# A change to a kernel

A Trainium2 kernel in raw Bass. Each change is traced through the code before it is run; then its result is given, and at the end why.

## The inputs

From the reference program:

~~~python
kernel_name = 'mk_decoder_postln_d2_seqx_r8_d99d10'
~~~

The reference program's inputs, by name, type and shape:

~~~text
x: float32 [64, 128, 128]
ctx_1024: float32 [64, 77, 128]
fside_BxSxS2_0: float32 [64, 128, 77]
mask_BxSxS2_ik1: int32 [64, 128, 77]
L0_attn_fw_Win: float32 [128, 512]
L0_attn_fw_convw: float32 [256, 4]
L0_attn_fw_convb: float32 [256]
L0_attn_fw_Wx: float32 [256, 40]
L0_attn_fw_Wdt: float32 [8, 256]
L0_attn_fw_bdt: float32 [256]
L0_attn_fw_Alog: float32 [256, 16]
L0_attn_fw_D: float32 [256]
L0_attn_fw_Wout: float32 [256, 128]
L0_attn_bw_Win: float32 [128, 512]
L0_attn_bw_convw: float32 [256, 4]
L0_attn_bw_convb: float32 [256]
L0_attn_bw_Wx: float32 [256, 40]
L0_attn_bw_Wdt: float32 [8, 256]
L0_attn_bw_bdt: float32 [256]
L0_attn_bw_Alog: float32 [256, 16]
L0_attn_bw_D: float32 [256]
L0_attn_bw_Wout: float32 [256, 128]
L0_attn_fwn_w: float32 [128]
L0_attn_fwn_b: float32 [128]
L0_attn_fin_w: float32 [128]
L0_attn_fin_b: float32 [128]
L0_attn_ff_W1: float32 [128, 256]
L0_attn_ff_b1: float32 [256]
L0_attn_ff_W2: float32 [256, 128]
L0_attn_ff_b2: float32 [128]
L0_xattn_wq_k: float32 [128, 128]
L0_xattn_wq_b: float32 [128]
L0_xattn_wk_k: float32 [128, 128]
L0_xattn_wk_b: float32 [128]
L0_xattn_wv_k: float32 [128, 128]
L0_xattn_wv_b: float32 [128]
L0_xattn_wo_k: float32 [128, 128]
L0_xattn_wo_b: float32 [128]
L0_ffn_ln1_g: float32 [128]
L0_ffn_ln1_b: float32 [128]
L0_ffn_ln2_g: float32 [128]
L0_ffn_ln2_b: float32 [128]
L0_ffn_wq: float32 [128, 128]
L0_ffn_bq: float32 [128]
L0_ffn_wk: float32 [128, 128]
L0_ffn_bk: float32 [128]
L0_ffn_wv: float32 [128, 128]
L0_ffn_bv: float32 [128]
L0_ffn_wo: float32 [128, 128]
L0_ffn_bo: float32 [128]
L0_ffn_gate_w: float32 [128, 8]
L0_ffn_gate_b: float32 [8]
L0_ffn_w1: float32 [8, 128, 512]
L0_ffn_b1: float32 [8, 512]
L0_ffn_w2: float32 [8, 512, 128]
L0_ffn_b2: float32 [8, 128]
L1_attn_Wq: float32 [128, 128]
L1_attn_Wk: float32 [128, 128]
L1_attn_Wv: float32 [128, 128]
L1_attn_Wo: float32 [128, 128]
L1_attn_qn_w: float32 [8]
L1_attn_kn_w: float32 [8]
L1_xattn_wq_w: float32 [128, 128]
L1_xattn_wq_b: float32 [128]
L1_xattn_wk_w: float32 [128, 128]
L1_xattn_wk_b: float32 [128]
L1_xattn_wv_w: float32 [128, 128]
L1_xattn_wv_b: float32 [128]
L1_xattn_wo_w: float32 [128, 128]
L1_xattn_wo_b: float32 [128]
L1_ffn_clip_x: float32 [1]
L1_ffn_clip_down: float32 [1]
L1_ffn_w_gate: float32 [352, 128]
L1_ffn_w_up: float32 [352, 128]
L1_ffn_w_down: float32 [128, 352]
~~~

## The kernel

This version passes the check below. Parts that the changes do not touch are left out, as marked.

~~~python
from contextlib import ExitStack
import numpy as np
import concourse.bass as bass
from concourse import mybir
F32 = mybir.dt.float32
BF16 = mybir.dt.bfloat16
I32 = mybir.dt.int32
ALU = mybir.AluOpType
ACT = mybir.ActivationFunctionType
AX = mybir.AxisListType
P = 128
B, S, D = 64, 128, 128
S2 = 77
H, DH = 16, 8
GB = 4
NG = B // GB
GT = GB * S
# ... lines 18 to 21 left out
        self.sem, self.per = sem, per
    def at(self, t, j=0):
        v = t * self.per + j
        return max(v, 0) if isinstance(v, int) else v
class Chain:
    def __init__(self, sem):
        self.sem, self.base, self.n = sem, 0, 0
    def start(self, base):
        self.base, self.n = base, 0
    def next(self):
        self.n += 1
        return self.base + self.n
def looped(eng, sem, turns, per, prologue, body, tail):
    chain = Chain(sem)
    prologue(eng, chain)
    base = chain.n
    chain.start(base)
    body(eng, chain, 0)
    base += chain.n
    with eng.Fori(1, turns - 1) as i:
        chain.start((i - 1) * per + base)
        body(eng, chain, i)
    assert chain.n == per, chain.n
    base += (turns - 2) * per
    chain.start(base)
    body(eng, chain, turns - 1)
    chain.start(base + chain.n)
    tail(eng, chain)
def attention(nc, const, banks, tag, x_in, x_out, wq, wk, wv, wo, scale, bq=None, bk=None, bv=None, bo=None,
              ctx=None, mask=None, gate=None, ln=None, rms=None, normed=True):
    sk = S if ctx is None else S2
    kt = GB * sk
    PARTS = 3
# ... lines 55 to 66 stand in the diff
        slot = {"x": -8, "qt": -7, "kt": -6, "qn": -3, "kn": -2, "v": 3}
        later = {"v": 1, "high": 0, "middle": 1, "squares": 0, "root": 1, "norm": 2}
    elif ln is not None:
        slot, later = {"x": -5, "q": -4, "k": -3, "v": 3}, {"v": 3, "high": 1, "middle": 2}
    else:
        slot, later = {"x": -7, "q": -5, "c": -4, "k": -3, "v": 3}, {"v": 3, "high": 1, "middle": 2}
    out_at = 3 if ctx is None else 2
    uses = sorted(slot, key=lambda u: slot[u])
    NU = len(uses)
    nu = {u: n for n, u in enumerate(uses)}
    Q, K = ("qn", "kn") if rms else ("q", "k")
    part_slot = (slot[Q], slot[K])
    LOADS = 1 + (ctx is not None) + (mask is not None)
    def due(z, now, i, l, last):
        g = 2 * i + l + (1 if z >= 0 else 2)
        return now == z % 16 and not (last and g >= NG), g, (1 - l if z >= 0 else l)
    with ExitStack() as st:
        def sb(name, shape, dt=F32):
            return st.enter_context(nc.sbuf_tensor(f"{tag}_{name}", shape, dt))
        def sem(name, per=1):
            return Count(nc.alloc_semaphore(f"{tag}_{name}"), per)
        dram_q = nc.dram_tensor(f"{tag}_q_parts", (2, PARTS, P, GT), BF16, kind="Internal").ap()
# ... lines 89 to 96 left out
        cx = sb("cx", [P, GB, D]) if ctx is not None else None
# ... lines 98 to 100 left out
        gp = sb("gp", [P, 2, GB, S2]) if gate is not None else None
        xn = sb("xn", [P, GB, D]) if ln is not None else None
        xT = sb("xT", [P, GT])
        cT = sb("cT", [P, kt]) if ctx is not None else xT
        qf = sb("qf", [P, 2, GT])
        qr = sb("qr", [P, 2, GT])
        qp = sb("qp", [P, 2, PARTS, GT], BF16)
        qtok = sb("qtok", [P, 2, GB, D]) if rms else None
        sq = sb("sq", [P, 2, GB * D]) if rms else None
        ms = sb("ms", [P, 3, 2, GB * H]) if rms else None
        eps = sb("eps", [P, 1]) if rms else None
        Qs = sb("Qs", [P, 2, H, GT], BF16)
        Ks = sb("Ks", [P, 2, H, kt], BF16)
        vS = sb("vS", [P, 2, GB, D])
        vB = sb("vB", [P, 2, H, VT])
        sm = sb("sm", [P, 2, H, S2]) if mask is not None else None
        den = sb("den", [P, 8, H]) if gate is not None else None
        nm = sb("nm", [P, 2, 3, H])
        nmp = sb("nmp", [P, 2, PARTS, H], BF16)
        nmT = sb("nmT", [P, 2, S], BF16)
        pT = sb("pT", [P, 2, H, S])
        ou = sb("ou", [P, 2, S])
        rden = sb("rden", [P, H])
        on = sb("on", [P, D])
        oT = sb("oT", [P, S])
        r = sb("r", [P, 2, D])
        stat = sb("stat", [P, 2, 8])
        var = sb("var", [P, 2, 2])
        lst = sb("lst", [P, GB, 8]) if ln is not None else None
        lvar = sb("lvar", [P, 2, GB]) if ln is not None else None
        s_w = sem("weights"); s_setup = sem("setup"); s_zero = sem("zeroed"); s_xp = sem("x_loaded"); s_xr = [sem(f"residual_loaded{l}", 16) for l in range(2)]
        s_xpfree = sem("x_used"); s_pb = sem("proj_written", NU); s_pf = sem("proj_evacuated", NU)
        s_hi = sem("hi_ready", 2); s_r1 = sem("rest1_ready", 2)
        s_mid = sem("mid_ready", 2); s_lo = sem("lo_ready", 2)
        s_ps = sem("parts_stored", 16 * (PARTS + 1)); s_stk = [sem(f"stack_loaded{l}", 16 * FILLS) for l in range(2)]
# ... lines 136 to 142 stand in the diff
        s_ot = sem("out_turned"); s_on = sem("out_normed"); s_o2 = sem("out_turned_back"); s_oT = sem("oT")
        s_y = sem("y"); s_r = sem("residual"); s_v = sem("var"); s_pw = sem("pow"); s_xo = sem("x_done") if normed else s_r
        s_xb = sem("residual_biased"); s_store = sem("stored"); s_bq = sem("q_bias_scaled"); s_dve = nc.alloc_semaphore(f"{tag}_dve_done")
        s_pool = nc.alloc_semaphore(f"{tag}_pool_chain")
        s_step = nc.alloc_semaphore(f"{tag}_passed")
        s_use = s_st if gate is None else s_S
# ... lines 149 to 155 stand in the diff
        o_g = x_out.rearrange("(g b) t d -> g t b d", b=GB)
# ... lines 157 to 162 stand in the diff
        def _(sp):
            n = 0
            def load_w(dst, src):
                sp.dma_start(dst, src).then_inc(s_w.sem, 16)
            for j, t in enumerate((wq, wk, wv, wo)):
                load_w(w[:, j, :], t)
            for j, t in enumerate((bq, bk)):
                if t is not None:
                    load_w(bqk[:, j:j + 1], t.rearrange("(d a) -> d a", a=1))
            if rms:
                for j, t in enumerate(rms):
                    load_w(bqk[:, j:j + 1], t)
            if bv is not None:
                load_w(bvb[:], bv.rearrange("(a d) -> a d", a=1).to_broadcast([P, D]))
# ... lines 177 to 181 left out
            def load_x(g, par):
# ... lines 183 to 185 left out
                if ctx is not None:
                    sp.dma_start(cx[0:S2], ctx.rearrange("(g b) t d -> g t b d", b=GB)[g]).then_inc(s_xp.sem, 16)
                if mask is not None:
                    sp.dma_start(mi[:], mask.rearrange("(g b) t d -> g t b d", b=GB)[g]).then_inc(s_xp.sem, 16)
            def load_gate(g, par):
                if gate is not None:
                    sp.wait_ge(s_pg.sem, s_pg.at((g - 1) * GB))
                    sp.sem_inc(s_step, 1)
                    sp.dma_start(gp[:, par], gate.rearrange("(g b) t d -> g t b d", b=GB)[g]).then_inc(s_gp[par].sem, 16)
            def save_parts(g, par):
                def save(dst, src):
                    sp.dma_start(dst.rearrange("a p t -> p a t"), src).then_inc(s_ps.sem, 16)
                sp.wait_ge(s_lo.sem, s_lo.at(g, 1))
                save(dram_q[par], qp[:, 0])
                sp.wait_ge(s_lo.sem, s_lo.at(g, 2))
                at = 0
                for part, times in enumerate(K_TIMES):
                    save(dram_k[par, at:at + times], qp[:, 1, part:part + 1, 0:kt].to_broadcast([P, times, kt]))
                    at += times
            def fill_stack(g, par):
                def fill(stack_rows, parts):
                    sp.dma_start(stack_rows.rearrange("p h t -> p (h t)"),
                                 parts.rearrange("a (d h) t -> (a d) (h t)", d=DH)).then_inc(s_stk[par].sem, 16)
                sp.wait_ge(s_ps.sem, s_ps.at(g + 1))
# ... lines 210 to 215 stand in the diff
                sp.wait_ge(s_store.sem, s_store.at((g - 1) * 16))
                sp.sem_inc(s_step, 1)
                sp.dma_start(xr[:, par], x_g[g]).then_inc(s_xr[par].sem, 16)
            def store(g, par):
                sp.wait_ge(s_xo.sem, s_xo.at((g + 1) * GB))
                sp.sem_inc(s_step, 1)
                sp.dma_start(o_g[g], xr[:, par]).then_inc(s_store.sem, 16)
            def turn(i, first=False, last=False):
                for l in range(2):
                    g = 2 * i + l
                    if not last:
                        load_x(g + 2, l)
                    if not (last and l):
                        save_parts(g + 1, 1 - l)
# ... lines 230 to 239 left out
            sp.wait_ge(s_zero.sem, NZ)
# ... lines 241 to 249 left out
        def _(pe):
# ... lines 251 to 255 left out
            def prep(u, g, par):
                use(g, u)
                if u == "x":
# ... lines 259 to 262 left out
                    for b in range(GB):
                        src = xn[:, b, :] if ln is not None else xp[:, par, b, :]
                        ins = pe.transpose(bankP[:, b * S:(b + 1) * S], src, ident[:])
                if u == "c":
                    for b in range(GB):
                        ins = pe.transpose(bankP[:, b * S2:(b + 1) * S2], cx[0:S2, b, :], ident[0:S2, 0:S2])
# ... lines 269 to 276 left out
                if u in ("qn", "kn"):
                    t = 0 if u == "qn" else 1
                    pe.wait_ge(s_qn.sem, s_qn.at(g, t + 1))
                    for b in range(GB):
                        ins = pe.transpose(bankP[:, b * S:(b + 1) * S], qtok[:, t, b, :], ident[:])
                if u == "v":
                    for b in range(GB):
                        ins = pe.matmul(bankP[0:sk, b * D:(b + 1) * D], cT[:, b * sk:(b + 1) * sk], w[:, 2, :],
                                        start=True, stop=True)
                done(ins)
            def scores(i, lb, c):
                b, l, q = 8 * i + lb, lb // GB, lb % GB
                if c == 0 and q == 0:
                    pe.wait_ge(s_stk[l].sem, s_stk[l].at(i + 1))
                    if mask is not None:
                        pe.wait_ge(s_neg.sem, s_neg.at(2 * i + l + 1))
                pe.wait_ge(s_read.sem, s_read.at(b, c + 1 - 2))
                if mask is not None:
                    o = bankS[c % 2][:, 0:4 * sk].rearrange("p (h k) -> p h k", h=4)
                    for part in range(2):
                        pe.matmul(o, hide[:, part, :], hidden[:, l, q, :].unsqueeze(1).to_broadcast([P, 4, S2]),
                                  start=(part == 0), stop=False)
                for h in range(4):
                    hh = 4 * c + h
                    ins = pe.matmul(bankS[c % 2][:, h * sk:(h + 1) * sk], Qs[:, l, hh, q * S:(q + 1) * S],
                                    Ks[:, l, hh, q * sk:(q + 1) * sk], start=(mask is None), stop=(mask is None or h == 3))
                ins.then_inc(s_S.sem, 1)
            def turn_max(b, lb):
                pe.wait_ge(s_nmp.sem, s_nmp.at(b + 1))
                pe.wait_ge(s_r.sem, s_r.at(b - 3))
# ... lines 307 to 322 stand in the diff
                pe.wait_ge(s_ev.sem, s_ev.at(b, c + 1 - 2))
                for h in range(4):
                    ins = pe.transpose(bankT[c % 2][0:sk, h * S:(h + 1) * S], sm[:, lb % 2, 4 * c + h, :], ident[:])
                ins.then_inc(s_tw.sem, 1)
            def values(b, lb, c):
                if c == 0:
                    pe.wait_ge(s_ou.sem, s_ou.at(b))
                    pe.wait_ge(s_vb.sem, s_vb.at(b + 1))
                if gate is not None:
                    pe.wait_ge(s_ev.sem, s_ev.at(b, c + 1))
                else:
                    pe.wait_ge(s_e.sem, s_e.at(b, c + 1))
                half = c // 2
                for j in range(4):
# ... lines 337 to 339 left out
            def turn_out(b):
# ... lines 341 to 343 left out
                for half in range(2):
                    ins = pe.transpose(bankY[:, half * VW:(half + 1) * VW], ou[:, half, :], ident[:])
                ins.then_inc(s_ot.sem, 1)
            def turn_back(b):
                pe.wait_ge(s_on.sem, s_on.at(b + 1))
                pe.transpose(bankY[:, 0:S], on[:], ident[:]).then_inc(s_o2.sem, 1)
            def out(b):
                pe.wait_ge(s_oT.sem, s_oT.at(b + 1))
                pe.wait_ge(s_r.sem, s_r.at(b))
                if gate is None:
                    pe.wait_ge(s_nmT.sem, s_nmT.at(min(b + 4, B) if isinstance(b, int) else b + 4))
                pe.matmul(bankM[:, 0:D], oT[:], w[:, 3, :], start=True, stop=True).then_inc(s_y.sem, 1)
            def step(i, lb, c, live):
                b = 8 * i + lb
                if live(0):
                    scores(i, lb, c)
# ... lines 360 to 372 stand in the diff
                    turn_out(b - 3)
                if c == out_at and live(4):
                    out(b - 4)
                if c == 3 and live(3):
                    turn_back(b - 3)
            def slots(i, lb, c, last):
                for u in uses:
                    now, g, par = due(slot[u], 4 * (lb % GB) + c, i, lb // GB, last)
                    if now:
                        prep(u, g, par)
            def turn(i, first=False, last=False):
                for lb in range(8):
                    for c in range(4):
                        step(i, lb, c, lambda k: not (first and lb < k))
# ... lines 387 to 391 left out
            pe.wait_ge(s_zero.sem, NZ)
# ... lines 393 to 402 left out
        def _(act):
# ... lines 404 to 410 left out
            def prep(u, g, par):
# ... lines 412 to 422 left out
                if u in ("q", "k", "qn", "kn"):
# ... lines 424 to 426 left out
                    k = {"scale": scale} if t == 0 else {}
                    if rms:
                        k = {"scale": bqk[:, t:t + 1]}
                    elif bias is not None:
                        k["bias"] = bqk[:, t:t + 1]
                    evac(g, u, qf[:, t, 0:n], bankP[:, 0:n], **k)
            def root(g):
                act.wait_ge(s_ms.sem, s_ms.at(g + 1))
                act.wait_ge(s_qn.sem, s_qn.at(g))
                act.activation(ms[:, 1], ms[:, 0], ACT.Sqrt, scale=1.0 / DH, bias=eps[:]).then_inc(s_rt.sem, 1)
            def exp(b, lm, c):
                p = lm % 2
                act.wait_ge(s_pv.sem, s_pv.at(b - 2, c + 1))
# ... lines 440 to 445 stand in the diff
                if c == 0:
                    act.wait_ge(s_tw.sem, s_tw.at(b - 1))
                    act.sem_inc(s_step, 1)
                for h in range(4 * c, 4 * c + 4):
                    ins = act.activation(sm[:, lm % 2, h, :], bankS[c % 2][:, (h - 4 * c) * S2:(h - 4 * c + 1) * S2], ACT.Exp, bias=nm[:, lm % 2, 0, h:h + 1],
                                         accum_out=den[:, lm, h:h + 1])
                ins.then_inc(s_e.sem, 1)
            def step(i, lb, c, live):
                b = 8 * i + lb
                if c == 0 and live(3):
                    act.wait_ge(s_pv.sem, s_pv.at(b - 3 + 1))
                    act.wait_ge(s_ot.sem, s_ot.at(b - 3))
                    act.activation(ou[:].rearrange("p a t -> p (a t)"), bankO[:, 0:2 * S], ACT.Copy).then_inc(s_ou.sem, 1)
                if gate is not None:
                    if c == 0 and live(1):
                        exp_rows(b - 1, (lb - 1) % 8, 3)
# ... lines 462 to 475 stand in the diff
                    if u != "v" and now:
                        prep(u, g, par)
                if rms:
                    now, g, par = due(slot["kt"] + later["root"], 4 * (lb % GB) + c, i, lb // GB, last)
                    if now:
                        root(g)
            def turn(i, first=False, last=False):
                for lb in range(8):
                    for c in range(4):
                        step(i, lb, c, lambda k: not (first and lb < k))
                        slots(i, lb, c, last)
            for g in range(2):
                for u in uses:
                    if rms and u == "qn":
                        root(g)
                    if u != "v" and (g == 0 or slot[u] < 0):
                        prep(u, g, g)
            turn(0, first=True)
            with act.Fori(1, TURNS - 1) as i:
                turn(i)
            turn(TURNS - 1, last=True)
            for k in range(TAIL):
                for c in range(4):
# ... lines 499 to 507 stand in the diff
            dve.wait_ge(s_setup.sem, 1)
            def front_stats(v, ch, g, par):
                v.wait_ge(s_xp.sem, (g + 1) * 16 * LOADS)
                v.wait_ge(s_xn.sem, s_xn.at(g))
                for b in range(GB):
                    ins = v.bn_stats(lst[:, b, 0:6], xp[:, par, b, :])
                ins.then_inc(ch.sem, 1)
                v.wait_ge(ch.sem, ch.next())
                v.sem_inc(s_step, 1)
                for b in range(GB):
                    ins = v.bn_aggr(lst[:, b, 6:8], lst[:, b, 0:6])
                ins.then_inc(ch.sem, 1)
                v.wait_ge(ch.sem, ch.next())
# ... lines 521 to 538 left out
            def squares(v, ch, g, t):
                v.wait_ge(s_sq.sem, s_sq.at(g, t + 1))
                v.wait_ge(s_rt.sem, s_rt.at(g))
                v.tensor_reduce(ms[:, 0, t, :].rearrange("p (b h) -> p b h", h=H),
                                sq[:, t, :].rearrange("p (b d h) -> p b h d", d=DH, h=H), AX.X, ALU.add).then_inc(s_ms.sem, 1)
            def rms_norm(v, ch, g):
# ... lines 545 to 547 left out
                for t in range(2):
                    v.wait_ge(s_pf.sem, s_pf.at(g, nu["qt" if t == 0 else "kt"] + 1))
                    q4 = qtok[:, t].rearrange("p b (d h) -> p b d h", d=DH)
                    v.tensor_tensor(q4, q4, ms[:, 2, t, :].rearrange("p (b h) -> p b h", h=H).unsqueeze(2).to_broadcast([P, GB, DH, H]), ALU.mult).then_inc(s_qn.sem, 1)
# ... lines 552 to 560 left out
            def value_rows(v, ch, g, par):
                v.wait_ge(s_pb.sem, s_pb.at(g, nu["v"] + 1))
                v.wait_ge(s_vb.sem, s_vb.at((g - 1) * GB))
                src = bankP[0:sk, :].rearrange("p (b d) -> p b d", b=GB)
                if bv is not None:
                    ins = v.tensor_tensor(vS[0:sk, par], src, bvb[0:sk, :].unsqueeze(1).to_broadcast([sk, GB, D]), ALU.add)
                else:
                    ins = v.tensor_copy(vS[0:sk, par], src)
# ... lines 569 to 582 left out
            def maximum(v, ch, b, lb, c):
                l, q, p = lb // GB, lb % GB, lb % 2
                v.wait_ge(s_S.sem, s_S.at(b, c + 1))
                if c == 0 and gate is None:
                    v.wait_ge(s_T.sem, s_T.at(b - 1))
                src = bankS[c % 2][:, 0:4 * sk].rearrange("p (h k) -> p h k", h=4)
                ready = s_Sf if mask is None else s_mx
                v.tensor_reduce(nm[:, p, 0, 4 * c:4 * c + 4], src, AX.X, ALU.max, negate=True).then_inc(ready.sem, 1)
            def split_maxima(v, ch, b, lb):
                p = lb % 2
                v.wait_ge(s_Sf.sem, s_Sf.at(b, 4))
                v.tensor_copy(nmp[:, p, 0, :], nm[:, p, 0, :]).then_inc(ch.sem, 1)
                v.wait_ge(ch.sem, ch.next())
                v.tensor_tensor(nm[:, p, 1, :], nm[:, p, 0, :], nmp[:, p, 0, :], ALU.subtract).then_inc(ch.sem, 1)
                v.wait_ge(ch.sem, ch.next())
# ... lines 598 to 606 stand in the diff
                v.wait_ge(s_pv.sem, s_pv.at(b - 2, c + 1))
                v.tensor_copy(pT[0:sk, lm % 2, 4 * c:4 * c + 4, :].rearrange("p h t -> p (h t)"), bankT[c % 2][0:sk, :]).then_inc(s_ev.sem, 1)
            def weighted(v, ch, b, lm):
                v.wait_ge(s_ot.sem, s_ot.at(b + 1))
                v.wait_ge(s_o2.sem, s_o2.at(b))
                o = bankY[:, 0:2 * VW].rearrange("p (h c) -> p h c", c=VC)
                if gate is not None:
                    v.wait_ge(s_e.sem, s_e.at(b + 1))
                v.reciprocal(rden[:], o[:, :, DH] if gate is None else den[:, lm, :].rearrange("p (a u j) -> p a j u", a=2, u=2)).then_inc(ch.sem, 1)
                v.wait_ge(ch.sem, ch.next())
                v.tensor_tensor(heads(on[:]), o[:, :, 0:DH], rden[:].unsqueeze(2).to_broadcast([P, H, DH]),
                                ALU.mult).then_inc(s_on.sem, 1)
            def add_residual(v, ch, b, lm, loaded, biased):
                v.wait_ge(s_y.sem, s_y.at(b + 1))
                if lm % GB == 0 and bo is None:
                    v.wait_ge(s_xr[lm // GB].sem, loaded)
                if lm % GB == 0 and bo is not None:
                    v.wait_ge(s_xb.sem, s_xb.at(biased))
                xrow = xr[:, lm // GB, lm % GB, :]
# ... lines 626 to 628 left out
                rr = r[:, lm % 2, :]
# ... lines 630 to 632 left out
                v.bn_stats(stat[:, lm % 2, 0:6], rr).then_inc(ch.sem, 1)
                v.wait_ge(ch.sem, ch.next())
                v.sem_inc(s_step, 1)
                v.bn_aggr(stat[:, lm % 2, 6:8], stat[:, lm % 2, 0:6]).then_inc(ch.sem, 1)
                v.wait_ge(ch.sem, ch.next())
                v.tensor_scalar(var[:, lm % 2, 0:1], stat[:, lm % 2, 7:8], EPS, None, ALU.add).then_inc(s_v.sem, 1)
            def norm(v, ch, b, lm):
                v.wait_ge(s_pw.sem, s_pw.at(b + 1))
                v.tensor_scalar(xr[:, lm // GB, lm % GB, :], r[:, lm % 2, :], stat[:, lm % 2, 6:7], var[:, lm % 2, 1:2],
                                ALU.subtract, ALU.mult).then_inc(s_xo.sem, 1)
            def step(v, ch, i, lb, c, live):
                b = 8 * i + lb
                if live(0):
                    maximum(v, ch, b, lb, c)
# ... lines 647 to 653 stand in the diff
                    if c > 0 and live(1):
                        weights_copied(v, ch, b - 1, (lb - 1) % 8, c - 1)
                if c == 1 and normed and live(5):
                    norm(v, ch, b - 5, (lb - 5) % 8)
                if c == 2 and live(3):
                    weighted(v, ch, b - 3, (lb - 3) % 8)
                if c == 3 and live(4):
                    t, lm = i + (lb - 4) // 8, (lb - 4) % 8
                    add_residual(v, ch, b - 4, lm, (t + 1) * 16, 2 * t + lm // GB + 1)
            def prologue(v, ch):
                for g in range(2):
                    for z, f in work:
                        if g == 0 or z < 0:
                            f(v, ch, g, g)
# ... lines 668 to 680 left out
            of_seq = (4 if gate is None else 1) + (2 if normed else 0)
# ... lines 682 to 684 left out
        def _(pool):
# ... lines 686 to 691 left out
            if gate is None:
# ... lines 693 to 701 left out
            if mask is not None:
                for part in range(2):
                    pool.wait_ge(s_pool, n)
                    pool.memset(hide[:, part, :], 0.0).then_inc(s_pool, 1)
                    pool.wait_ge(s_pool, n + 1)
                    pool.affine_select(out=hide[:, part, :], in_=hide[:, part, :], compare_op=ALU.not_equal, fill=-MASK[1 + part], base=0,
                                       pattern=[[-1, P]], channel_multiplier=1).then_inc(s_pool, 1)
# ... lines 709 to 711 left out
            pool.memset(Qs[:], 0.0).then_inc(s_zero.sem, 1)
            def front(g):
                if ln is not None:
                    pool.wait_ge(s_ln.sem, s_ln.at(g + 1))
                    pool.wait_ge(s_xn.sem, s_xn.at(g))
                    pool.tensor_tensor(lvar[:, 1, :], lvar[:, 0, :], half_pow[:, 0:GB], ALU.pow).then_inc(s_lp.sem, 1)
# ... lines 718 to 733 left out
            turned = "c" if ctx is not None else "x"
# ... lines 735 to 738 left out
            def spread(i, b, lm):
                l, q, p = lm // GB, lm % GB, lm % 2
# ... lines 741 to 745 left out
                src = vS[0:sk, l, q, :].rearrange("p (a j u d) -> p a u j d", a=2, u=2, d=DH)
                for half in range(2):
                    for u in range(2):
                        ins = pool.tensor_copy(columns(vB[0:sk, p], half, u, 0, DH), src[:, half, u])
                ins.then_inc(s_vb.sem, 1)
            def gated(b, lm, c, loaded):
                pool.wait_ge(s_e.sem, s_e.at(b, c + 1))
                if c == 0 and lm % GB == 0:
                    pool.wait_ge(s_gp[lm // GB].sem, loaded)
                ws = sm[:, lm % 2, 4 * c:4 * c + 4, :]
                pool.tensor_tensor(ws, ws, gp[:, lm // GB, lm % GB, :].unsqueeze(1).to_broadcast([P, 4, S2]), ALU.mult).then_inc(s_pg.sem, 1)
            def step(i, lb, c, live):
                b = 8 * i + lb
                if gate is not None:
                    if c < 2 and live(1):
                        gated(b - 1, (lb - 1) % 8, c + 2, None)
                    if c >= 2 and live(0):
                        gated(b, lb, c - 2, (i + 1) * 16)
                if c == 1 and lb % GB == 0 and bo is not None and live(1):
# ... lines 765 to 768 left out
                if c == 1 and live(1):
                    spread(i if lb else i - 1, b - 1, (lb - 1) % 8)
                if c == 0 and normed and live(5):
                    lm = (lb - 5) % 8
                    pool.wait_ge(s_v.sem, s_v.at(b - 5 + 1))
                    pool.wait_ge(s_xo.sem, s_xo.at(b - 5 - 1))
                    pool.tensor_tensor(var[:, lm % 2, 1:2], var[:, lm % 2, 0:1], half_pow[:, 0:1], ALU.pow).then_inc(s_pw.sem, 1)
# ... lines 776 to 794 left out
def experts(nc, const, banks, x, x1, y, a):
# ... lines 796 to 804 left out
    ident, half_pow = const["ident"], const["half_pow"]
    g_, b_, gw, gb, w1, b1, w2, b2 = [a["L0_ffn_" + n] for n in
                                      ("ln2_g", "ln2_b", "gate_w", "gate_b", "w1", "b1", "w2", "b2")]
    with ExitStack() as st:
        def sb(name, shape, dt=F32):
            return st.enter_context(nc.sbuf_tensor(f"moe_{name}", shape, dt))
        def sem(name, per=1):
            return Count(nc.alloc_semaphore(f"moe_{name}"), per)
# ... lines 813 to 856 left out
        s_zero = sem("rows_zeroed")
# ... lines 858 to 868 left out
        s_step = nc.alloc_semaphore("moe_passed")
# ... lines 870 to 874 left out
        block = st.enter_context(nc.Block())
# ... lines 876 to 880 left out
        def _(sp):
# ... lines 882 to 902 left out
            for z in range(GB):
                sp.dma_start(in_z[z], zero[:]).then_inc(s_zero.sem, 16)
# ... lines 905 to 937 left out
        def _(pe):
            pe.wait_ge(s_set.sem, 1)
            pe.wait_ge(s_wf.sem, 16 * NWF)
            def front(g, l):
# ... lines 942 to 945 left out
                for b in range(GB):
                    ins = pe.transpose(banks[l][:, b * S:(b + 1) * S], hs[:, l, b, 0:D], ident[:])
# ... lines 948 to 969 left out
            def turn_rows(i, l):
# ... lines 971 to 975 left out
                for b in range(GB):
                    ins = pe.transpose(banks[l][:, b * P:(b + 1) * P], hs[:, l, b, 0:D], ident[:])
# ... lines 978 to 1002 left out
            def turn(i, last=False):
                for l in range(2):
                    q = 2 * i + l
                    for j in range(GB):
                        if j + 1 < GB:
                            mids(q, l, j + 1)
                        elif not (last and l):
# ... lines 1010 to 1233 left out
        def _(pool):
# ... lines 1235 to 1244 left out
            then(pool.affine_select(out=below[:], in_=below[:], compare_op=ALU.is_gt, fill=0.0, base=0,
                                    pattern=[[1, P]], channel_multiplier=-1))
            then(pool.iota(full[:], [[P, TILES]], base=0, channel_multiplier=0, allow_small_or_imprecise_dtypes=True))
            then(pool.iota(number[:], [[1, SORTED]], base=0, channel_multiplier=0, allow_small_or_imprecise_dtypes=True))
            then(pool.iota(token[:].rearrange("p g b -> p (g b)"), [[P, TILES]], base=1, channel_multiplier=1, allow_small_or_imprecise_dtypes=True))
            then(pool.iota(spare[:].rearrange("p q b -> p (q b)"), [[P, SORTED]], base=B * S + 1, channel_multiplier=1, allow_small_or_imprecise_dtypes=True))
# ... lines 1251 to 1254 left out
            def powers(s_in, s_mid_, s_out, g, l):
                pool.wait_ge(s_in.sem, s_in.at(g + 1))
                pool.sem_inc(s_step, 1)
                pool.tensor_tensor(scl[:, g, 0, :], nv[:, l, 0, :], half_pow[:, 0:GB], ALU.pow).then_inc(s_mid_.sem, 1)
# ... lines 1259 to 1268 left out
            pool.wait_ge(s_zero.sem, 16 * GB)
# ... lines 1270 to 1301 left out
def mamba(nc, const, banks, x, y, a):
    DI, NS, RANK, CK, NC = 256, 16, 8, 4, 2
# ... lines 1304 to 1312 left out
    ident, half_pow = const["ident"], const["half_pow"]
# ... lines 1314 to 1349 left out
    ACT_AT = ({1: ["xT"], 12: ["c0"], 13: ["o"], 14: ["z0"], 16: ["o_norm", "c1"], 19: ["xd", "z1"], 21: ["dt0"], 25:
               ["dt1", "exp", "yT"], 27: ["log"], 29: ["m1"], 30: ["move"], 31: ["m0"]},
              {2: ["xT"], 3: ["f"], 8: ["f_norm"], 12: ["c1"], 14: ["c0"], 15: ["f_out"], 16: ["z0"], 18: ["z1",
               "xd"], 22: ["dt0"], 23: ["dt1"], 24: ["exp"], 26: ["log", "o"], 31: ["move", "o_norm"]})
# ... lines 1354 to 1359 left out
    def side(at, g, d, k):
        for what in at[d].get(k, []):
            name = what.split(":")[0]
            kind = name if name in PREP else ("o" if name in LAST else ("f" if name[0] == "f" and name != "far" else name))
            if kind in ("u", "move", "exp", "log", "split", "e", "dtu", "dt", "far"):
# ... lines 1365 to 1369 left out
    with ExitStack() as st:
        def sb(name, shape, dt=F32):
            return st.enter_context(nc.sbuf_tensor(f"m_{name}", shape, dt))
        def sem(name, per=1):
            return Count(nc.alloc_semaphore(f"m_{name}"), per)
# ... lines 1375 to 1422 left out
        s_u = sem("u"); s_tz = [sem(f"tanh_gate{c}") for c in range(NC)]; s_sz = sem("gate", 2); s_xd = sem("xd")
# ... lines 1424 to 1426 left out
        s_ab = sem("abs", 4); s_z = sem("exp_abs"); s_w1 = sem("one_plus"); s_ln = sem("log"); s_e = sem("correction")
# ... lines 1428 to 1438 left out
        turned_by = (ident, flip)
        convw = Bb[:, 0, 0:4, :].rearrange("p a t -> p (a t)")
        decays = (banks[0], dA[:, 0, :], banks[1], dA[:, 1, :])
        block = st.enter_context(nc.Block())
# ... lines 1443 to 1516 left out
        def _(pe):
# ... lines 1518 to 1520 left out
            def piece(at, what, n, g, l, d):
                name, _, part = what.partition(":")
                part = int(part or 0)
                k, m = at(name)
                o = banks[k]
                if part == 0:
# ... lines 1527 to 1534 left out
                if name in ("c0", "c1"):
                    if part == 0:
                        pe.wait_ge(s_pf[6].sem, s_pf[6].at(at("xT")[1] + 1))
                    ins = pe.matmul(o, wck[:, d, part, c * P:(c + 1) * P], xTp[:, :, part:part + S], start=(part == 0),
                                    stop=(part == CK - 1))
                    end = part == CK - 1
                if name in ("z0", "z1"):
                    ins = pe.matmul(o, win[:, d, DI + c * P:DI + (c + 1) * P], xTp[:, :, PADS:], start=True, stop=True)
                if name == "xd":
                    pe.wait_ge(s_u.sem, s_u.at(n + 1))
                    ins = pe.matmul(o[0:XM, :], wx[:, d, part, :], u[:, d, part, :], start=(part == 0), stop=(part == NC - 1))
                    end = part == NC - 1
# ... lines 1547 to 1549 left out
                if name == "o":
                    if part == 0:
                        ins = pe.matmul(o, turned_by[d][:], xg[:, l].rearrange("p b d -> p (b d)"), start=True, stop=False)
                    else:
                        pe.wait_ge(s_yz.sem, s_yz.at(n + 1))
                        for b in (2 * part - 2, 2 * part - 1):
# ... lines 1556 to 1558 left out
                    end = part == 2
                if name == "yT":
                    if part == 0:
                        pe.wait_ge(s_nrm.sem, s_nrm.at(2 * g + 2))
                        pe.sem_inc(s_step, 1)
                    for b in (2 * part, 2 * part + 1):
                        pe.matmul(o[:, b * S:(b + 1) * S], nrm[:, 0, b, :], ident[:], start=True, stop=False)
                        ins = pe.matmul(o[:, b * S:(b + 1) * S], nrm[:, 1, b, :], flip[:], start=False, stop=True)
                    end = part == 1
# ... lines 1568 to 1570 left out
                if name == "f":
                    if part == 0:
                        pe.wait_ge(s_md.sem, s_md.at(g + 1))
                    for b in (2 * part, 2 * part + 1):
                        for c in range(NC):
                            pe.matmul(o[:, b * D:(b + 1) * D], md[:, c, b * S:(b + 1) * S], w2[:, c, :], start=(c == 0), stop=False)
                        ins = pe.matmul(o[:, b * D:(b + 1) * D], yTb[:, b * S:(b + 1) * S], ident[:], start=False, stop=True)
                    end = part == 1
# ... lines 1579 to 1586 left out
            def add(n, k):
# ... lines 1588 to 1591 left out
                pe.matmul(banks[4 + c], ident[:], h[:, k % RING, :], start=(s == 0), stop=(s == NS - 1)).then_inc(s_ya.sem, 1)
# ... lines 1593 to 1598 left out
            def unit(g, l, d):
                n = 2 * g + d
                begins = not (isinstance(g, int) and n == 0)
                for k in range(SL):
# ... lines 1603 to 1606 left out
                    elif begins:
# ... lines 1608 to 1625 left out
        def _(act):
# ... lines 1627 to 1639 left out
            def prep(at, n, d, what):
# ... lines 1641 to 1680 left out
                if what == "exp":
# ... lines 1682 to 1685 left out
                if what == "log":
                    act.wait_ge(s_e.sem, s_e.at(n + 1))
# ... lines 1688 to 1698 left out
            def forward(at, g, l, what):
# ... lines 1700 to 1712 left out
                elif what == "f":
# ... lines 1714 to 1726 left out
            def work(at, what, g, l, d):
                if what == "o":
                    output(at, g if d else g - 1, 1 - d)
                elif what == "o_norm":
                    normed(nrm[:, 1 - d], nrm[:, 1 - d], 0, 2 * g + d - 1).then_inc(s_nrm.sem, 1)
                elif what in FF or what[:2] == "f_":
# ... lines 1733 to 1744 left out
            for what in ("xT", "c1", "c0", "z0", "z1", "xd", "move", "dt0", "dt1", "exp", "log"):
# ... lines 1746 to 1751 left out
        def _(dve):
            def prep(v, ch, at, n, d, what):
# ... lines 1754 to 1780 left out
                if what == "e":
                    v.wait_ge(s_w1.sem, s_w1.at(n + 1))
                    v.scalar_tensor_tensor(cc[:], tu[:], 1.0, cc[:], ALU.subtract, ALU.subtract).then_inc(s_e.sem, 1)
# ... lines 1784 to 1847 left out
            def work(v, ch, at, what, i, g, l, d):
                if what in LAST:
                    post(v, ch, at, 2 * g + d - 1, g if d else g - 1, 1 - d, what)
                elif what[:2] == "f_":
# ... lines 1852 to 1854 left out
            def unit(v, ch, i, g, l, d):
                n = 2 * g + d
                for k in range(SL):
# ... lines 1858 to 1860 left out
                    elif not (isinstance(g, int) and n == 0):
# ... lines 1862 to 1876 left out
        def _(pool):
# ... lines 1878 to 1887 left out
            then(pool.affine_select(out=flip[:], in_=flip[:], compare_op=ALU.not_equal, fill=1.0, base=-(P - 1),
                                    pattern=[[1, P]], channel_multiplier=1))
            then(pool.memset(selC[:], 0.0))
            for part in range(3):
                then(pool.affine_select(out=selC[:], in_=selC[:], compare_op=ALU.not_equal, fill=1.0, base=-32 * part,
                                        pattern=[[-1, NS], [0, P]], channel_multiplier=1))
# ... lines 1894 to 1910 left out
            def power(j, n):
                pool.wait_ge(s_var[j].sem, s_var[j].at(n + 1))
                pool.tensor_tensor(ovar[:, j, 1, :], ovar[:, j, 0, :], half_pow[:, 0:GB], ALU.pow).then_inc(s_pw[j].sem, 1)
# ... lines 1914 to 1922 left out
            def work(what, g, d):
# ... lines 1924 to 1926 left out
                elif what == "o_pow":
                    power(0, n - 1)
                elif what == "f_pow":
                    power(1, g - 1)
                elif what == "out_pow":
# ... lines 1932 to 1949 left out
def quantized(nc, const, banks, x, y, a):
    I = 352
# ... lines 1952 to 1957 left out
    ident, identb, ones_row, half_pow = const["ident"], const["identb"], const["ones_row"], const["half_pow"]
    with ExitStack() as st:
        def sb(name, shape, dt=F32):
            return st.enter_context(nc.sbuf_tensor(f"q_{name}", shape, dt))
        def sem(name, per=1):
            return Count(nc.alloc_semaphore(f"q_{name}"), per)
# ... lines 1964 to 2008 left out
        s_pool = nc.alloc_semaphore("q_pool_setup"); s_step = nc.alloc_semaphore("q_passed")
# ... lines 2010 to 2018 left out
        block = st.enter_context(nc.Block())
# ... lines 2020 to 2037 left out
        def _(pe):
            def spread(n):
                pe.wait_ge(s_top.sem, s_top.at(0, n + 1))
                pe.transpose(bankD[0:1, 0:P], top[:, n:n + 1] if n < 2 else wscale[:, 2 * IC:2 * IC + 1], ident[:]).then_inc(s_tt.sem, 1)
                pe.wait_ge(s_t1.sem, s_t1.at(0, n + 1))
                pe.matmul(bankD[:, P:P + (1 if n < 2 else D)], ones_row[:], top1[:, n:n + 1] if n < 2 else drow[:],
                          start=True, stop=True).then_inc(s_tb.sem, 1)
            pe.wait_ge(s_wq.sem, s_wq.at(1))
            for c in range(2 * IC):
                ins = pe.transpose(bankAb[:, c * P:(c + 1) * P], wq[:, c, :], identb[:])
            ins.then_inc(s_wt.sem, 1)
            pe.wait_ge(s_wT.sem, s_wT.at(0, 1))
            for c in range(IC):
                n = P if c < 2 else IL
                ins = pe.transpose(bankAb[0:n, c * P:(c + 1) * P], wdq[:, c * P:c * P + n], identb[:])
# ... lines 2053 to 2055 left out
            def turned(g):
# ... lines 2057 to 2059 left out
                for b in range(GB):
                    ins = pe.transpose(bankAb[:, b * S:(b + 1) * S], xqb[:, b * S:(b + 1) * S], identb[:])
# ... lines 2062 to 2274 left out
        def _(pool):
# ... lines 2276 to 2285 left out
            def scales(g, l):
                pool.wait_ge(s_ov.sem, s_ov.at(g + 1))
                pool.sem_inc(s_step, 1)
                pool.tensor_tensor(osc[:, g, 0, :], ovar[:, l, 0, :], half_pow[:, 0:GB], ALU.pow).then_inc(s_pw.sem, 1)
                pool.wait_ge(s_pw.sem, s_pw.at(g + 1))
                pool.sem_inc(s_step, 1)
                pool.tensor_tensor(osc[:, g, 1, :], osc[:, g, 0, :], ovar[:, l, 1, :], ALU.mult).then_inc(s_op.sem, 1)
            add(0, 0)
            add(1, 1)
            scales(0, 0)
            with pool.Fori(1, TURNS) as i:
                for l in range(2):
                    add(2 * i + l, l)
                    scales(2 * i + l - 1, 1 - l)
            scales(NG - 1, 1)
def constants(nc, st, banks):
# ... lines 2302 to 2308 stand in the diff
        @block.gpsimd
# ... lines 2310 to 2328 stand in the diff
        return [a[pre + n] for n in names]
    def mamba_stage(x, y):
        mamba(nc, const, banks, x, y, a)
    def cross0(x, y):
        attention(nc, const, banks, "x0", x, y, *of("L0_xattn_", "wq_k", "wk_k", "wv_k", "wo_k"), root8,
                  *of("L0_xattn_", "wq_b", "wk_b", "wv_b", "wo_b"), ctx=a["ctx_1024"], mask=a["mask_BxSxS2_ik1"],
                  gate=a["fside_BxSxS2_0"])
    def front_attention(x, y):
        attention(nc, const, banks, "f0", x, y, *of("L0_ffn_", "wq", "wk", "wv", "wo"), root8,
                  *of("L0_ffn_", "bq", "bk", "bv", "bo"), ln=of("L0_ffn_", "ln1_g", "ln1_b"), normed=False)
    def attention1(x, y):
        attention(nc, const, banks, "a1", x, y, *of("L1_attn_", "Wq", "Wk", "Wv", "Wo"), DH ** -0.5,
                  rms=of("L1_attn_", "qn_w", "kn_w"))
    def cross1(x, y):
        attention(nc, const, banks, "x1", x, y, *of("L1_xattn_", "wq_w", "wk_w", "wv_w", "wo_w"), root8,
                  *of("L1_xattn_", "wq_b", "wk_b", "wv_b", "wo_b"), ctx=a["ctx_1024"])
    def quantized_stage(x, y):
        quantized(nc, const, banks, x, y, a)
    run = {"M": mamba_stage, "X": cross0, "N": attention1, "Y": cross1, "Q": quantized_stage}
    with ExitStack() as st:
        banks = [st.enter_context(nc.psum_tensor(f"bank{n}", [P, 512], F32))[:] for n in range(8)]
        const = constants(nc, st, banks)
        x = a["x"]
        for n, stage in enumerate(stages):
            y = out if n == len(stages) - 1 else nc.dram_tensor(f"x_stage{n}", (B, S, D), F32, kind="Internal").ap()
            if stage == "F":
# ... lines 2355 to 2357 left out
                with nc.cleanup_on_exit():
                    experts(nc, const, banks, x, x1, y, a)
# ... lines 2360 to 2370 left out
def kernel(**inputs):
# ... lines 2372 to 2375 left out
    for name, value in inputs.items():
# ... lines 2377 to 2379 left out
        if name in TILED:
            v = np.repeat(v, H).reshape(P, 1)
        if name in BY_WIDTH:
            v = v.reshape(-1, H, DH)[:, HEADS].swapaxes(1, 2).reshape(v.shape)
# ... lines 2384 to 2393 left out
~~~

## The check

Each version is built for the chip and then run in the instruction-level simulator with its race detector on. The run must end, and the outputs must be finite and agree with the reference within bounds. A version can fail by a data race, a semaphore race, a deadlock, NaN or inf, wrong values, a read of memory that it has not written, or a refusal by the build. The simulator fills memory that was never written with NaN and refuses most reads of bytes that still belong to an earlier tile.

## Change 1, to the kernel above

~~~diff
--- before.py
+++ after.py
@@ -55,12 +55,14 @@
     K_TIMES = (3, 2, 1)
     Q_ROWS = (0, 8 * DH, 10 * DH)
     K_ROWS = ((0, 0, 3), (8 * DH, 3, 6))
-    FILLS = len(Q_ROWS) + len(K_ROWS)
+    MAX_ROW = 96
+    FILLS = len(Q_ROWS) + len(K_ROWS) + (ctx is None)
+    T_AT = 3
     VC, VT = 16, 32
     VW = H // 2 * VC
     TURNS = NG // 2
     TAIL = 6
-    ident, identb, ones_row, sel = const["ident"], const["identb"], const["ones_row"], const["sel"]
+    ident, identb = const["ident"], const["identb"]
     half_pow = const["half_pow"]
     norm_at = (-8, -7)
     if rms:
@@ -136,7 +138,7 @@
         s_ln = sem("front_var", 1); s_lp = sem("front_pow", 1); s_xn = sem("front_norm", 1)
         s_neg = sem("neg_ready"); s_sq = sem("squares", 2); s_ms = sem("sums_of_squares", 2); s_rt = sem("roots"); s_qn = sem("qk_normed", 2)
         s_S = sem("scores", 4); s_Sf = sem("scores_used", 4); s_nmp = sem("max_parts"); s_T = sem("max_transposed")
-        s_nmT = sem("max_rows"); s_st = sem("shifted", 4); s_e = sem("exp", 4)
+        s_nmT = sem("max_rows"); s_mr = [sem(f"max_rows_placed{p}", 16) for p in range(2)]; s_st = sem("shifted", 4); s_e = sem("exp", 4)
         s_gp = [sem(f"gate_loaded{l}", 16) for l in range(2)]; s_tw = sem("weights_turned", 4); s_ev = sem("weights_copied", 4)
         s_mx = sem("row_maxima", 4) if mask is not None else None
         s_pg = sem("gated", 4); s_vb = sem("values_spread"); s_pv = sem("pv", 4); s_ou = sem("pv_evacuated")
@@ -149,7 +151,7 @@
         s_read = s_Sf if gate is None else s_e
         bankS, bankT, bankO, bankP, bankM, bankY = banks[0:2], banks[2:4], banks[4], banks[5], banks[6], banks[7]
         bankMb = bankM.bitcast(BF16)
-        NZ = 2 + (gate is None) + (sk < P)
+        NZ = 3 + (sk < P)
         NW = sum(1 for t in (bq, bk, bv, bo) if t is not None) + 4 + (2 if ln is not None else 0) + (2 if rms else 0)
         block = st.enter_context(nc.Block())
         x_g = x_in.rearrange("(g b) t d -> g t b d", b=GB)
@@ -157,6 +159,10 @@
         def columns(t, half, u, lo, n):
             c = 2 * half + u
             return t[:, 4 * c:4 * c + 4, u * VC + lo:u * VC + lo + n]
+        def turned_chunk(c):
+            return (1, c - T_AT) if c >= T_AT else (2, c - T_AT + 4)
+        def placed(i, lb):
+            return s_mr[lb % 2].sem, s_mr[lb % 2].at(4 * (i + lb // 8) + lb % 8 // 2 + 1)
         def heads(t):
             return t.rearrange("p (h d) -> p h d", h=H)
         @block.sync
@@ -210,6 +216,8 @@
                 sp.wait_ge(s_use.sem, s_use.at((g - 1) * GB))
                 for row, parts in zip(Q_ROWS, K_TIMES):
                     fill(Qs[row:row + parts * DH, par], dram_q[par, 0:parts])
+                if gate is None:
+                    sp.dma_start(Qs[MAX_ROW:MAX_ROW + PARTS, par], Qs[MAX_ROW + PARTS:MAX_ROW + 2 * PARTS, par]).then_inc(s_stk[par].sem, 16)
                 for row, lo, hi in K_ROWS:
                     fill(Ks[row:row + (hi - lo) * DH, par], dram_k[par, lo:hi])
             def residual(g, par):
@@ -307,16 +315,15 @@
                 pe.sem_inc(s_step, 1)
                 pe.transpose(bankMb[0:PARTS * H, 0:S], nmp[:, lb % 2].rearrange("p a h -> p (a h)"),
                              identb[:]).then_inc(s_T.sem, 1)
-            def shifted(b, lb, c):
+            def shifted(b, lb, c, rows):
                 l, q = lb // GB, lb % GB
-                pe.wait_ge(s_nmT.sem, s_nmT.at(b + 1))
+                pe.wait_ge(*rows)
                 pe.wait_ge(s_e.sem, s_e.at(b, c + 1 - 2))
                 for h in range(4):
                     hh = 4 * c + h
                     o = bankT[c % 2][0:sk, h * S:(h + 1) * S]
-                    pe.matmul(o, Ks[:, l, hh, q * sk:(q + 1) * sk], Qs[:, l, hh, q * S:(q + 1) * S],
-                              start=True, stop=False)
-                    ins = pe.matmul(o, sel[:, hh, 0:sk], nmT[:, lb % 2, :], start=False, stop=True)
+                    ins = pe.matmul(o, Ks[:, l, hh, q * sk:(q + 1) * sk], Qs[:, l, hh, q * S:(q + 1) * S],
+                                    start=True, stop=True)
                 ins.then_inc(s_st.sem, 1)
             def turn_weights(b, lb, c):
                 pe.wait_ge(s_pg.sem, s_pg.at(b, c + 1))
@@ -360,13 +367,12 @@
                 if gate is not None:
                     if live(1):
                         turn_weights(b - 1, (lb - 1) % 8, c)
-                elif c == 0:
-                    if live(2):
-                        shifted(b - 2, (lb - 2) % 8, 3)
-                    if live(1):
+                else:
+                    k, chunk = turned_chunk(c)
+                    if live(k):
+                        shifted(b - k, (lb - k) % 8, chunk, placed(i, lb - k))
+                    if c == 0 and live(1):
                         turn_max(b - 1, (lb - 1) % 8)
-                elif live(1):
-                    shifted(b - 1, (lb - 1) % 8, c - 1)
                 if live(2):
                     values(b - 2, (lb - 2) % 8, c)
                 if c == 1 and live(3):
@@ -440,6 +446,11 @@
                 act.wait_ge(s_st.sem, s_st.at(b, c + 1))
                 src = bankT[c % 2][0:sk, :]
                 act.activation(pT[0:sk, p, 4 * c:4 * c + 4, :].rearrange("p h t -> p (h t)"), src, ACT.Exp).then_inc(s_e.sem, 1)
+            def place_rows(b, lm, rows):
+                act.wait_ge(s_nmT.sem, s_nmT.at(b + 1))
+                act.sem_inc(s_step, 1)
+                q = lm % GB
+                act.dma_start(Qs[MAX_ROW:MAX_ROW + PARTS, lm // GB, :, q * S:(q + 1) * S], nmT[0:PARTS * H, lm % 2, :]).then_inc(rows, 16)
             def exp_rows(b, lm, c):
                 act.wait_ge(s_mx.sem, s_mx.at(b, c + 1))
                 act.sem_inc(s_step, 1)
@@ -462,14 +473,15 @@
                     if c > 0 and live(0):
                         exp_rows(b, lb, c - 1)
                 else:
-                    if c == 0 and live(2):
-                        exp(b - 2, (lb - 2) % 8, 3)
-                    if c > 0 and live(1):
-                        exp(b - 1, (lb - 1) % 8, c - 1)
+                    k, chunk = turned_chunk(c)
+                    if live(k):
+                        exp(b - k, (lb - k) % 8, chunk)
                 if c == 0 and live(4):
                     act.wait_ge(s_o2.sem, s_o2.at(b - 4 + 1))
                     act.wait_ge(s_y.sem, s_y.at(b - 4))
                     act.activation(oT[:], bankY[:, 0:S], ACT.Copy).then_inc(s_oT.sem, 1)
+                if c == 0 and live(1) and gate is None:
+                    place_rows(b - 1, (lb - 1) % 8, placed(i, lb - 1)[0])
             def slots(i, lb, c, last):
                 for u in uses:
                     now, g, par = due(slot[u], 4 * (lb % GB) + c, i, lb // GB, last)
@@ -499,9 +511,8 @@
                     step(TURNS, k, c, lambda n: k < n)
         @block.vector
         def _(dve):
-            dve.memset(Ks[:], 0.0).then_inc(s_zero.sem, 1)
-            if gate is None:
-                dve.memset(nmT[:], 0.0).then_inc(s_zero.sem, 1)
+            dve.memset(Ks[0:MAX_ROW], 0.0).then_inc(s_zero.sem, 1)
+            dve.memset(Ks[MAX_ROW:P], 1.0 if gate is None else 0.0).then_inc(s_zero.sem, 1)
             if sk < P:
                 dve.memset(pT[:], 0.0).then_inc(s_zero.sem, 1)
             dve.wait_ge(s_w.sem, 16 * NW)
@@ -598,9 +609,9 @@
                 v.tensor_copy(nmp[:, p, 1, :], nm[:, p, 1, :]).then_inc(ch.sem, 1)
                 v.wait_ge(ch.sem, ch.next())
                 v.tensor_tensor(nmp[:, p, 2, :], nm[:, p, 1, :], nmp[:, p, 1, :], ALU.subtract).then_inc(s_nmp.sem, 1)
-            def maxima_rows(v, ch, b, lm):
+            def maxima_rows(v, ch, b, lm, rows):
                 v.wait_ge(s_T.sem, s_T.at(b + 1))
-                v.wait_ge(s_st.sem, s_st.at(b - 1))
+                v.wait_ge(*rows)
                 v.tensor_copy(nmT[0:PARTS * H, lm % 2, :], bankMb[0:PARTS * H, 0:S]).then_inc(s_nmT.sem, 1)
             def weights_copied(v, ch, b, lm, c):
                 v.wait_ge(s_tw.sem, s_tw.at(b, c + 1))
@@ -647,7 +658,7 @@
                     if c == 3 and gate is None:
                         split_maxima(v, ch, b, lb)
                 if c == 0 and live(1) and gate is None:
-                    maxima_rows(v, ch, b - 1, (lb - 1) % 8)
+                    maxima_rows(v, ch, b - 1, (lb - 1) % 8, placed(i, lb - 3))
                 if gate is not None:
                     if c == 0 and live(2):
                         weights_copied(v, ch, b - 2, (lb - 2) % 8, 3)
@@ -2302,7 +2313,6 @@
     ident = st.enter_context(nc.sbuf_tensor("ident", [P, P], F32))
     identb = st.enter_context(nc.sbuf_tensor("identb", [P, P], BF16))
     ones_row = st.enter_context(nc.sbuf_tensor("ones_row", [1, P], F32))
-    sel = st.enter_context(nc.sbuf_tensor("sel", [P, H, P], BF16))
     half_pow = st.enter_context(nc.sbuf_tensor("half_pow", [P, 4 * GB], F32))
     s = nc.alloc_semaphore("constants")
     with nc.Block() as block:
@@ -2310,19 +2320,15 @@
         def _(pool):
             pool.memset(ident[:], 0.0).then_inc(s, 1)
             pool.memset(identb[:], 0.0).then_inc(s, 1)
-            pool.memset(sel[:], 0.0).then_inc(s, 1)
             pool.memset(ones_row[:], 1.0).then_inc(s, 1)
             pool.memset(half_pow[:], -0.5).then_inc(s, 1)
-            pool.wait_ge(s, 5)
+            pool.wait_ge(s, 4)
             pool.affine_select(out=ident[:], in_=ident[:], compare_op=ALU.not_equal, fill=1.0, base=0,
                                pattern=[[-1, P]], channel_multiplier=1).then_inc(s, 1)
             pool.affine_select(out=identb[:], in_=identb[:], compare_op=ALU.not_equal, fill=1.0, base=0,
                                pattern=[[-1, P]], channel_multiplier=1).then_inc(s, 1)
-            for part in range(3):
-                pool.affine_select(out=sel[:], in_=sel[:], compare_op=ALU.not_equal, fill=1.0, base=-part * H,
-                                   pattern=[[-1, H], [0, P]], channel_multiplier=1).then_inc(s, 1)
-                pool.wait_ge(s, 8 + part)
-    return {"ident": ident, "identb": identb, "ones_row": ones_row, "sel": sel, "half_pow": half_pow}
+            pool.wait_ge(s, 6)
+    return {"ident": ident, "identb": identb, "ones_row": ones_row, "half_pow": half_pow}
 def build(nc, a, out, stages="MXFNYQ"):
     root8 = float(1.0 / np.sqrt(8.0))
     def of(pre, *names):
~~~

### Trace

**Step 1. The hunks, in order.**
- `FILLS` gains `(ctx is None)`. `MAX_ROW = 96` and `T_AT = 3` are new, and `sel` is no longer read.
- New `s_mr`, two semaphores with 16 per placement.
- `NZ = 3 + (sk < P)`.
- New helpers `turned_chunk` and `placed`.
- `fill_stack`: a DMA Qs[99:102] -> Qs[96:99] on `s_stk[par]` under `gate is None`.
- PE `shifted`: one matmul per head, waiting on `placed`. The chunk schedule moves.
- ACT: `place_rows` DMAs nmT into Qs rows 96..98, and `exp` is rescheduled.
- DVE: Ks is memset in two pieces, the nmT memset goes, and `maxima_rows` waits on `placed` instead of `s_st`.
- Constants: `sel` and its counts are removed.

**Step 2. Rows of the stacks.** `Q_ROWS` is (0, 64, 80) with 3, 2 and 1 parts of 8 rows: 0..23, 64..79, 80..87. `K_ROWS` gives 0..23 and 64..87. Rows 96..98 are therefore free. Ks rows 96..127 hold 1.0 where `gate is None`, and Qs rows 99..127 stay 0 from `pool.memset(Qs[:], 0.0)`. One matmul then adds exactly the three max parts of a head. For scores, rows 96..98 of Qs must be 0. With a gate, Ks there is 0.0. The memsets start at partitions 0 and 96 and together cover 128.

**Step 3. Zeroing count.** Two Ks memsets, one Qs memset, and pT when sk is 77: 3 or 4, which equals `NZ`. nmT rows 48..127 are no longer written, and `nmT[0:PARTS * H, ...]` is the only read left, rows 0..47.

**Step 4. Constants.** Four memsets, `wait_ge(s, 4)`, two selects, `wait_ge(s, 6)`. The printed stages take `ident`, `identb`, `ones_row` and `half_pow`. The experts' lines around their unpacking are partly left out.

**Step 5. `placed` arithmetic.** b = 8i + lb is number b//2 of its parity. For i=0, lb=0: 4*0 + 0 + 1 = 1, so 16. For i=2, lb=-1: parity 1, 4*(2-1) + 3 + 1 = 8, and b=15 is the eighth odd one. For DVE at i=0, lb=1: `placed(0, -2)` is -4 + 3 + 1 = 0, a free pass. The tail at TURNS, lb=0 and k=1 gives b = 63: 4*7 + 3 + 1 = 32, correct. Placement b needs nmT(b), which waits for placement b-2, so only one DMA is in flight per semaphore.

**Step 6. Chunk order.** `turned_chunk`: c=0,1,2 gives (2,1), (2,2), (2,3), and c=3 gives (1,0). At step b, chunks 1, 2, 3 of b-2 run, then chunk 0 of b-1, a monotone sequence for `s_st` and `s_e`. First turn: b=0 chunk 0 is at lb=1, c=3, its chunk 1 at lb=2, c=0. Tail: b=63 chunk 0 at k=0, c=3, chunks 1..3 at k=1. `values(b-2, c)` needs exp chunk c of b-2: chunk 0 from the step before, chunk 3 from c=2. `exp` waits `s_pv.at(b - 2, c + 1)` for its pT half, which was consumed at least a step earlier. bankT's reuse is held by `s_e.at(b, c + 1 - 2)`.

**Step 7. Can the new waits form a cycle?** Step b, c=0: PE issues scores(b,0), shifted(b-2,1), then turn_max(b-1). The shifted needs placement b-2, issued by ACT in step b-1 once DVE copied nmT(b-2). ACT's exp(b-2,1) follows shifted(b-2,1), and its later place_rows(b-1) needs turn_max(b-1), which PE reaches without it. DVE's maxima_rows(b-1) needs that transpose and placement b-3. No cycle appears. `out(b-4)` still waits `s_nmT.at(b)`, protecting bankM's maxima.

**Step 8. The placement DMA.** The destination is [3, 16, 128] and the source [48, 128], both 6144 bf16 elements. Source row a*16+h matches destination (a, h). Both partition axes are dim 0, and ACT may issue plain DMAs. The Trainium skill does not say whether unequal dimension grouping is accepted; this remains a small build uncertainty. Scores(b) ended before its maxima existed, and other q use other columns, so no live reader meets these bytes.

**Step 9. Resetting rows 96..98.** `s_use` is `s_st` without a gate, and `s_st.at((g - 1) * GB)` covers group g-2's last shifted. That shifted follows its placement. The reset cannot overtake a reader or placement. Source rows 99..101 are zeroed ahead of `sp.wait_ge(s_zero.sem, NZ)`.

**Step 10. Does `FILLS` match the DMAs per stage?** The count uses `ctx is None`, the issue uses `gate is None`.
- x0: ctx and gate given. 5 DMAs, FILLS 5.
- f0 and a1: neither given. 6 DMAs, FILLS 6.
- x1: `ctx=a["ctx_1024"]` with no gate. 3 + 1 + 2 = 6 DMAs, FILLS 3 + 2 + 0 = 5.

For x1, each fill adds 96 to `s_stk[par]`, while PE waits `s_stk[l].at(i + 1)` = 80(i+1).

**Step 11. x1 by hand.** Group 0, par 0: six DMAs of 16, wait 80. "DMA: Bandwidth & Descriptors" in the Trainium skill says engines finish independently, DMAs on one queue are not completion-ordered, and only the full increment means all has landed. Any mix of increments summing to 80 out of 96 opens the wait, leaving for instance Ks[64:88] or the zero rows in flight. At i=1 the total can reach 192 against a wait for 160, so 64 of the second fill's 96 are enough. At i=7 (last) the wait is 640, while the seven earlier fills have already left 672: it passes before the eighth fill adds anything. Nothing else printed orders scores after the fill. The surplus never causes a hang.

**Step 12. Weighing.** The earlier stages M, X, F, N close on the printed lines. In stage Y the wait of 80 over six unordered DMAs can be met by different increments. The unordered PE read of Qs and Ks against the late fill is a data race from the same cause, and stale values would follow from that. The semaphore ambiguity exists at the wait itself, ahead of the matmul's read, so a semaphore race is forecast first, with a data race as the near alternative.

Verdict before the run: it fails with a semaphore race (chance of passing: 4 in 100).

### Result

The version failed with a semaphore race.

~~~text
SemaphoreRace: PE (I-29824) waits for semaphore $115 x1_stack_loaded0 >= 80, which can be met by SP (I-29574) (incremented it to 16), SP (I-29575) (incremented it to 32), SP (I-29576) (incremented it to 48), SP (I-29577) (incremented it to 64), SP (I-29578) (incremented it to 80) and also by SP (I-29575) (incremented it to 32), SP (I-29576) (incremented it to 48), SP (I-29577) (incremented it to 64), SP (I-29578) (incremented it to 80), SP (I-29579) (incremented it to 96): on hardware the wait may pass after either.
~~~

## Trying a fix

Steps 10 and 11 found this fault. `x1_stack_loaded0 >= 80` stands for `FILLS` of 5, while SP increments it to 96 with six DMAs, I-29574 to I-29579. The reset is issued under `gate is None`, so `FILLS` has to count it under that condition; x1 needs the reset itself.

~~~diff
--- before.py
+++ after.py
@@ -57,5 +57,5 @@
     K_ROWS = ((0, 0, 3), (8 * DH, 3, 6))
     MAX_ROW = 96
-    FILLS = len(Q_ROWS) + len(K_ROWS) + (ctx is None)
+    FILLS = len(Q_ROWS) + len(K_ROWS) + (gate is None)
     T_AT = 3
     VC, VT = 16, 32
~~~

x1 then counts 96 per fill, so PE waits for all six DMAs, and the next fill of the same half still waits on `s_use`. x0 keeps 5, and f0 and a1 keep 6. No memory or instruction is added. The remaining risk is a second fault in x1 or in the stage behind it, such as the placement into rows 96 to 98 with 77 keys, which the stop at the first wait hid. Chance of passing: 91 in 100.

The patched version passed the check.

The run confirms that a count of six for `x1` closes the semaphore race, and the check found no second fault behind it, the placement into rows 96 to 98 with 77 keys included; the patched version was not run on a chip. The patch cures the fault: PE waits for exactly the DMAs that SP issues. It gives up no overlap and no part of the change, and the printed code shows no other place to mend.

## Why change 1 failed

The rule comes from the message and from the Trainium skill's page "DMA: Bandwidth & Descriptors": DMAs finish independently, so only the full count shows that all data landed. A chip would be harmed too, since PE could read Qs or Ks rows still in flight. Before the change `fill_stack` issued the same five fills in every stage and `FILLS` counted five, with no condition on either side.

The trace in hindsight. Steps 10 and 11 decided it, and their figures hold on recount. The surplus covers a whole fill already at i=5, where the wait of 480 equals five earlier fills of 96. The near alternative of step 12, a data race, has the same cause, and the run of the patched version reports none. Step 8's open doubt, whether [3, 16, 128] from [48, 128] is accepted, is settled for the build and the simulator by that run. Step 4 rested partly on left-out lines around the experts' unpacking, and the pass bears it out.

To carry over. When a DMA is added to a group that shares one semaphore, check that the constant that sizes the wait counts it exactly where it is issued: the two conditions may be written differently, but the counts must agree for every configuration that calls the function.
